# A change to a kernel

A Trainium2 kernel in raw Bass. Each change is traced through the code before it is run; then its result is given, and at the end why.

## The inputs

From the reference program:

~~~python
kernel_name = 'mk_xattn_ffn_d2_seqx_r4_5df01b'
~~~

The reference program's inputs, by name, type and shape:

~~~text
x: float32 [2, 1024, 256]
ctx_1024: float32 [2, 154, 256]
mask_SxS2_fk1: float32 [1024, 154]
L0_xattn_Wq: float32 [256, 256]
L0_xattn_bq: float32 [256]
L0_xattn_Wk: float32 [256, 256]
L0_xattn_bk: float32 [256]
L0_xattn_Wv: float32 [256, 256]
L0_xattn_bv: float32 [256]
L0_ffn_w_router: float32 [16, 256]
L0_ffn_gate_up_proj: float32 [16, 256, 1024]
L0_ffn_down_proj: float32 [16, 512, 256]
L0_ffn_w_gate: float32 [512, 256]
L0_ffn_w_up: float32 [512, 256]
L0_ffn_w_down: float32 [256, 512]
L1_xattn_fm_w: float32 [16, 16]
L1_xattn_fm_b: float32 [16]
L1_xattn_fc_w: float32 [256, 512]
L1_xattn_fc_b: float32 [256]
L1_ffn_centroids: float32 [64, 256]
L1_ffn_expert_biases: float32 [64]
L1_ffn_Ws_up: float32 [256, 128]
L1_ffn_Ws_down: float32 [128, 256]
L1_ffn_W_up: float32 [64, 256, 128]
L1_ffn_W_down: float32 [64, 128, 256]
~~~

## The kernel

This version passes the check below. Parts that the changes do not touch are left out, as marked.

~~~python
import math
from contextlib import ExitStack
import concourse.bass as bass
from concourse import mybir
F32 = mybir.dt.float32
F16 = mybir.dt.float16
I32 = mybir.dt.int32
U32 = mybir.dt.uint32
ALU = mybir.AluOpType
ACT = mybir.ActivationFunctionType
X_AXIS = mybir.AxisListType.X
P = 128
# ... lines 13 to 15 left out
def build(nc, x, ctxT, mask, WqT, bq, Wk, bk, Wv, bv, w_routerT, gate_up, down, w_gateT, w_upT, w_downT,
          fm_wT, fm_b, fc_wT, fc_b, centroidsT, expert_biases, Ws_up, Ws_down, W_up, W_down, out):
    TOK, D = x.shape
# ... lines 19 to 21 left out
    KC = D // P
# ... lines 23 to 27 left out
    E1, _, F1 = W_up.shape
# ... lines 29 to 36 left out
    NX1 = 192
    assert NX0 >= E0 - 1 + TOK // P and NX1 >= E1 - 1 + TOK * TOP1 // P
    RING = 8
    GROUPS0, GROUPS1 = COLS0 // RING, NX1 // RING
# ... lines 41 to 48 left out
    AHEAD = 16
    HELD = 24
# ... lines 51 to 53 left out
    with ctx:
# ... lines 55 to 58 left out
        for shared, names in (
# ... lines 60 to 69 left out
            ("query1_psum", ("xn3T_ps", "qf_ps")),
            ("norm3_steps", ("x2", "stats3", "mv3", "var3", "xn3", "x2b")),
            ("norm4_steps", ("x3", "stats4", "mv4", "var4", "xn4")),
            ("router1_steps", ("hs1", "biased", "best1", "rep1", "sel1", "sig_d1", "place1", "sig1")),
            ("weights1_steps", ("w_exp1", "w_sig", "w_sel", "w_sum")),
            ("shares1_steps", ("w_sume", "w_inv")),
            ("keys1_steps", ("key1", "sel_sum1", "slots1", "slot1")),
            ("places1_psum", ("count1_ps", "end1_ps", "expert1_ps", "row1_ps")),
            ("places1_steps", ("count1", "ntiles1", "tiles1", "start1", "began1", "active1", "origin1", "first1", "shift1",
                               "row1", "row_of1", "expert_of1")),
            ("gates1_steps", ("idx_y", "w_col")),
            ("route_psum", ("count_ps", "base_ps", "end_ps", "row_ps")),
            ("route_steps", ("count", "ntiles", "end", "key_all", "key", "slot_i", "hi_i", "hi", "lo_", "lo")),
        ):
            for i, name in enumerate(names):
                STEPS[name] = (shared, i + 1, len(names))
        def tiles0(k):
            return (NX0 - k + RING - 1) // RING
        def turns0(n):
            return RING - 1 if isinstance(n, int) and n == GROUPS0 - 1 else RING
        LATER = {}
        for k in range(RING):
            LATER[f"x1_in{k}"] = (f"rows_out{k}", 16 * tiles0(k))
        for i in range(4):
            LATER[f"sums_in{i}"] = (f"w0_in{i}", 32 * ((NX0 - i + 3) // 4))
        for i, (name, loads) in enumerate((("ctx_in", NB + 6), ("mask_in", 1), ("ffn0_in", 4), ("small1_in", 6))):
# ... lines 96 to 103 stand in the diff
            name = LATER[name][0] if name in LATER else name
            if name not in sems:
                sems[name] = ctx.enter_context(nc.semaphore(name))
            return sems[name]
        def nth(name, n):
            if name in LATER:
                return n + LATER[name][1]
            if name not in STEPS:
# ... lines 112 to 117 stand in the diff
        ident = sb("ident", [P, P])
        tri = sb("tri", [P, P], F16)
        triinc = sb("triinc", [P, P], F16)
        ones16 = sb("ones16", [P, P], F16)
        ones_row = sb("ones_row", [1, P])
        iota16 = sb("iota16", [P, NX1], F16)
        step128 = sb("step128", [P, NT])
        token_id = sb("token_id", [P, NT])
        neg_half = sb("neg_half", [P, NT])
        stats = sb("stats", [P, 6])
        mv_all = sb("mv_all", [P, NT, 2])
        rstd_all = sb("rstd_all", [P, NT])
        mv = sb("mv", [P, 2])
        var_eps = sb("var_eps", [P, 1])
        rstd = sb("rstd", [P, 1])
        stats4 = sb("stats4", [P, 6])
        mv4 = sb("mv4", [P, 2])
        var4 = sb("var4", [P, 1])
        rstd4 = sb("rstd4", [P, 1])
        small = sb("small", [P, 64])
        yg_odd = sb("yg_odd", [P, D])
        rank = sb("rank", [P, NT, E0])
        sel = sb("sel", [P, NT, E1], F16)
        weight = sb("weight", [P, NT, E1])
        sel_sum = sb("sel_sum", [P, E1], F16)
        tiles_of = sb("tiles_of", [P, 6])
        tiles16 = sb("tiles16", [P, 1 + P], F16)
        ended = sb("ended", [P, NX1], F16)
# ... lines 146 to 152 left out
        expert_of = sb("expert_of", [1, NX1], I32)
# ... lines 154 to 158 left out
        pos1 = sb("pos1", [1, NX1])
# ... lines 160 to 162 left out
        row_of = sb("row_of", [1, NX1], I32)
        w_col = sb("w_col", [P, AHEAD])
        idx_y = sb("idx_y", [P, AHEAD], I32)
# ... lines 166 to 184 left out
        R = sb("R", [P, E1 * KC * P + E1 * D])
# ... lines 186 to 217 left out
        msk = r(TPB, S2)
        xn1, xn1T, s0, p0, p0T = r(D), r(KC, P), r(S2), r(2, P), r(2, P)
        xn2, xn2T, xs0 = r(D), r(KC, P), r(D)
        th0, a0, h0 = r(F0), r(F0), r(FC0, P)
        g0, y0 = r(RING, D), r(RING, D)
        x0T, sg0, e0T = r(2, KC, P), r(2, F0), r(2, FC0, P)
        key0 = r(NT, E0)
        head_at = r(HG, SL)
        one_lo0 = r(4 * P // 2).bitcast(F16).rearrange("p (k n) -> p k n", k=4)
        one_hi0 = r(4 * COLS0 // 2).bitcast(F16).rearrange("p (k n) -> p k n", k=4)
        NUP = E1 * KC * F1
        w_up1 = R[:, 0:NUP].rearrange("p (e c f) -> p e c f", e=E1, c=KC)
        w_dn1 = R[:, NUP:NUP + E1 * D].rearrange("p (e d) -> p e d", e=E1)
        LATE = 24
        r = carver(R, NUP + (E1 - LATE) * D)
        prob = r(2, S2 * HG)
        probT, leftT = r(2, HG, P), r(2, P)
        yg_even, xn3, xn3T, qf = r(D), r(D), r(KC, P), r(2, NG, P)
        ofT, oT, inv_wide = r(NG, P), r(NG, P), r(NH, FD)
        th1, hs1T = r(P), r(P)
        q = carver(Q)
        kbd, vb, vl = q(NB, NH, S2), q(NB, NH, FD), q(NB, NH, FD)
        fcw, wsu, wsd, cen = q(NG, D), q(KC, F1), q(D), q(KC, E1)
        fcb, ebb = q(D), q(E1)
        fm2, fmr, fmc, fmk = q(2, P), q(P), q(1), q(1)
        xn4T = q(KC, P)
# ... lines 244 to 250 stand in the diff
        def bank(b):
            return PS[:, b, :]
        x_t = x.rearrange("(t p) d -> p t d", p=P)
        out_t = out.rearrange("(t p) d -> t p d", p=P)
# ... lines 255 to 260 stand in the diff
                body(t)
            body(NT - 1)
        def group_loop(eng, groups, body):
            body(0)
            with eng.Fori(1, groups - 1, 1) as n:
                body(n)
            body(groups - 1)
        def xn4(t):
            return pay[:, t % PAY, 0:D]
        def yg(u):
            return yg_odd[:, :] if u % 2 else yg_even
        def row(ap, t):
            return ap[:, bass.ts(t, 1), :].rearrange("p a d -> p (a d)")
        @block.sync
        def _(sp):
            for b in range(NB):
                sp.dma_start(cT[:, b], chunks(ctxT[b])).then_inc(S("ctx_in"), 16)
            for dst, src in ((wk, Wk), (wq, WqT), (wv, Wv)):
                sp.dma_start(dst, chunks(src)).then_inc(S("ctx_in"), 16)
            sp.dma_start(bkc, bk).then_inc(S("ctx_in"), 16)
            sp.dma_start(bqc, bq).then_inc(S("ctx_in"), 16)
            sp.dma_start(bvb, bv.partition_broadcast(P)).then_inc(S("ctx_in"), 16)
            sp.dma_start(msk, mask.rearrange("(t p) k -> p t k", p=P)).then_inc(S("mask_in"), 16)
            for dst, src in ((wr, w_routerT), (wg, w_gateT), (wu, w_upT), (wd, w_downT)):
                sp.dma_start(dst, chunks(src)).then_inc(S("ffn0_in"), 16)
            for dst, src in ((fcw, fc_wT), (wsu, Ws_up), (cen, centroidsT)):
# ... lines 287 to 303 left out
            def load0(n, k):
# ... lines 305 to 307 left out
                if some(j - WB + 1):
                    sp.wait_ge(S("dn0"), j - WB + 1)
                e = sp.value_load(expert_of[0:1, bass.ts(j, 1)], min_val=0, max_val=E0 - 1)
                gu, dn = expert_w[k % WB]
                sp.dma_start(gu, gate_up[bass.ts(e, 1), :, :].rearrange("a (c p) f -> p (a c) f", p=P)).then_inc(S(f"w0_in{k % WB}"), 16)
                sp.dma_start(dn, down[bass.ts(e, 1), :, :].rearrange("a (c p) f -> p (a c) f", p=P)).then_inc(S(f"w0_in{k % WB}"), 16)
            def out0(n, k):
                sp.wait_ge(S("y0"), n * RING + k + 1)
                sp.dma_start(routed0[bass.ts(n * RING + k, P), :], y0[:, k]).then_inc(S(f"rows_out{k}"), 16)
# ... lines 317 to 326 left out
                out0(GROUPS0 - 1, k)
            sp.wait_ge(S("y0"), NX0)
            for k in range(RING):
                sp.wait_ge(S(f"rows_out{k}"), 16 * tiles0(k))
                sp.wait_ge(S(f"rows_in{k}"), 16 * GROUPS0)
            sp.wait_ge(S("setup1_done"), 1)
            EB = 8
            for i in range(2):
                sp.wait_ge(S(f"yg{i}"), 16)
            for e in range(0, E1, EB):
                for c in range(KC):
                    sp.dma_start(w_up1[:, e:e + EB, c], W_up[e:e + EB, c * P:(c + 1) * P].rearrange("e p f -> p e f")).then_inc(S("w1_in"), 16)
            for e in range(0, E1, EB):
                if e == E1 - LATE:
                    sp.wait_ge(S("o_ps"), NG * NT)
                if e == E1 - EB:
                    sp.wait_ge(S("attention1_done"), 1)
                sp.dma_start(w_dn1[:, e:e + EB], W_down[e:e + EB].rearrange("e f d -> f e d")).then_inc(S("w1_in"), 16)
            sp.wait_ge(S("row_of1"), nth("row_of1", 1))
            for j in range(NX1):
                if j % RING == 0:
                    _, at = nc.values_load_multi_w_load_instructions(row_of[0:1, j:j + RING], engines=(sp.engine,), min_val=0, max_val=E1 * QROWS - P,
                                                                     skip_runtime_bounds_check_because="the row names whole tiles of the regions alone")
                if j == 0:
                    for i in range(PAY):
                        sp.wait_ge(S(f"queued{i}"), 16 * TOP1 * (NT // PAY))
# ... lines 353 to 359 stand in the diff
                sp.wait_ge(S(f"placed{k}"), nth(f"placed{k}", 16 * (NX1 // RING)))
            for t in range(NT):
                if t >= SUMS:
                    sp.wait_ge(S("final"), t - SUMS + 1)
                sp.dma_start(sums1[:, t % SUMS], routed1[DUMPS + t * P * TOP1:DUMPS + (t + 1) * P * TOP1, :].rearrange("(p k) d -> p k d", k=TOP1)).then_inc(S(f"sums_in{t % SUMS}"), 16)
            sp.wait_ge(S("out_stored"), 16 * NT)
        def route_totals(pe, E, L):
            pe.wait_ge(S("sel_total"), L + 1)
            pe.matmul(bank(0)[0:E, 0:1], sel_sum[:, 0:E], ones16[:, 0:1], start=True, stop=True).then_inc(S("count_ps"), 1)
        def route_bases(pe, E, L):
            pe.wait_ge(S("tiles"), 2 * (L + 1))
            pe.matmul(bank(1)[:, 0:E], tiles16[0:E, 1:1 + P], tri[0:E, 0:E], start=True, stop=True).then_inc(S("base_ps"), 1)
            pe.matmul(bank(2)[0:E, 0:1], triinc[0:E, 0:E], tiles16[0:E, 0:1], start=True, stop=True).then_inc(S("end_ps"), 1)
        def route_row(pe, E, NX, L):
            pe.wait_ge(S("ended"), L + 1)
            pe.matmul(bank(3)[0:1, 0:NX], ones16[0:E, 0:1], ended[0:E, 0:NX], start=True, stop=True).then_inc(S("row_ps"), 1)
        def scalar_makes(k, L):
            return L == 1 and k % 2 == 1
        def route_vector(dve, key, one_lo, one_hi, E, NX, per, L):
            n = NT * per
            dve.wait_ge(S("count_ps"), nth("count_ps", L + 1))
            dve.tensor_copy(tiles_of[0:E, 0:1], bank(0)[0:E, 0:1]).then_inc(S("count"), 1)
            dve.wait_ge(S("count"), nth("count", L + 1))
            dve.tensor_scalar(small[0:E, 0:NT], step128[0:E, :], tiles_of[0:E, 0:1], 0.0, ALU.is_lt, ALU.add,
                              accum_out=tiles_of[0:E, 1:2]).then_inc(S("ntiles"), 1)
            dve.wait_ge(S("ntiles"), nth("ntiles", L + 1))
            dve.tensor_copy(tiles16[0:E, 0:1], tiles_of[0:E, 1:2]).then_inc(S("tiles"), 1)
            dve.tensor_scalar(tiles16[0:E, 1:1 + P], ones16[0:E, :], tiles_of[0:E, 1:2], None, ALU.mult).then_inc(S("tiles"), 1)
            dve.wait_ge(S("base_ps"), nth("base_ps", L + 1))
            dve.tensor_scalar(base[:, 0:E], bank(1)[:, 0:E], float(P), 1.0, ALU.mult, ALU.add).then_inc(S("base"), 1)
# ... lines 390 to 396 left out
            dve.tensor_tensor(key, key, sel[:, :, 0:E], ALU.mult).then_inc(S("key"), 1)
# ... lines 398 to 412 left out
            dve.tensor_scalar(slot_lo[:, 0:n], slot_hi[:, 0:n], -float(P), -1.0, ALU.mult, ALU.add).then_inc(S("lo_"), 1)
# ... lines 414 to 416 left out
            def pair4(i, t=None):
                for k in range(4):
# ... lines 419 to 421 left out
                    if not scalar_makes(k, L):
                        dve.tensor_scalar(one_lo[:, k, :], iota16[:, 0:P], slot_lo[:, bass.ts(m, 1)], None, ALU.is_equal).then_inc(S("one_lo"), 1)
                    tok = token_id[:, bass.ts(m if t is None else t, 1)]
                    dve.tensor_scalar(one_hi[:, k, 0:NX], iota16[:, 0:NX], slot_hi[:, bass.ts(m, 1)], tok, ALU.is_equal, ALU.mult).then_inc(S("one_hi"), 1)
# ... lines 426 to 440 left out
        def _(pe):
# ... lines 442 to 466 left out
            def xn1_T(u):
# ... lines 468 to 470 left out
                for c in range(KC):
                    i = pe.transpose(bank(0)[:, c * P:(c + 1) * P], xn1[:, c * P:(c + 1) * P], ident[:, :])
# ... lines 473 to 480 left out
            def probs0_T(u):
# ... lines 482 to 484 left out
                for c in range(2):
                    i = pe.transpose(bank(2)[:, c * P:(c + 1) * P], p0[:, c, :], ident[:, :])
# ... lines 487 to 494 left out
            def xn2_T(u):
# ... lines 496 to 498 left out
                for c in range(KC):
                    i = pe.transpose(bank(4)[:, c * P:(c + 1) * P], xn2[:, c * P:(c + 1) * P], ident[:, :])
# ... lines 501 to 521 left out
            def down0(t, half):
                if half == 0:
                    pe.wait_ge(S("h0"), nth("h0", t + 1))
                    pe.wait_ge(S("rank0"), nth("rank0", t + 1))
                for f in range(half * FC0 // 2, (half + 1) * FC0 // 2):
                    i = pe.matmul(bank(7)[:, 0:D], h0[:, f, :], wd[:, f, :], start=(f == 0), stop=(f == FC0 - 1))
                if half == 1:
# ... lines 529 to 586 left out
            def keep_clock(n, b=3):
                for _ in range(n):
                    pe.matmul(bank(b)[:, 0:P], ident[:, :], ident[:, :], start=True, stop=True)
# ... lines 590 to 607 left out
            def x0_T(n, k):
# ... lines 609 to 611 left out
                if some(j - 1):
                    pe.wait_ge(S("x0T"), j - 1)
                for c in range(KC):
                    i = pe.transpose(bank(4 + p)[:, c * P:(c + 1) * P], g0[:, k, c * P:(c + 1) * P], ident[:, :])
                i.then_inc(S("x0T_ps"), 1)
            def gate_up0(n, k):
# ... lines 618 to 620 left out
                pe.wait_ge(S("x0T"), j + 1)
                if some(j - 1):
                    pe.wait_ge(S("e0T"), j - 1)
                for half in range(2):
                    for f in range(FC0):
                        for c in range(KC):
                            at = half * F0 + f * P
                            i = pe.matmul(bank(2 * half + p)[:, f * P:(f + 1) * P], expert_w[k % WB][0][:, c, at:at + P], x0T[:, p, c, :], start=(c == 0), stop=(c == KC - 1))
                    i.then_inc(S("eg0_ps" if half == 0 else "eu0_ps"), 1)
            def expert_down0(n, k):
                j = n * RING + k
                p = k % 2
                pe.wait_ge(S("e0T"), j + 1)
                if some(j - 1):
                    pe.wait_ge(S("y0"), j - 1)
                for f in range(FC0):
                    i = pe.matmul(bank(6 + p)[:, 0:D], e0T[:, p, f, :], expert_w[k % WB][1][:, f, :], start=(f == 0), stop=(f == FC0 - 1))
                i.then_inc(S("dn0"), 1)
# ... lines 639 to 659 left out
            pe.wait_ge(S("sg0x"), NX0)
            pe.wait_ge(S("x0T"), NX0)
            pe.wait_ge(S("y0"), NX0)
# ... lines 663 to 671 left out
            def xn3_T(u):
# ... lines 673 to 677 left out
                for c in range(KC):
                    i = pe.transpose(bank(5)[:, c * P:(c + 1) * P], xn3[:, c * P:(c + 1) * P], ident[:, :])
# ... lines 680 to 697 left out
            def probs1_T(t, g):
# ... lines 699 to 703 left out
                for h in range(HG):
                    i = pe.transpose(bank(4)[:, h * P:(h + 1) * P], prob[:, p].rearrange("p (k h) -> p h k", h=HG)[:, h, 0:P], ident[:, :])
# ... lines 706 to 712 left out
                pe.transpose(bank(5)[0:SL * HG, 0:P], prob[:, p, P * HG:S2 * HG], ident[:, :]).then_inc(S("leftT_ps"), 1)
# ... lines 714 to 727 left out
            def inv_T(t):
# ... lines 729 to 732 left out
                for g in range(NG):
                    i = pe.transpose(bank(7)[:, g * P:(g + 1) * P], inv_wide[:, HG * g:HG * (g + 1), :].rearrange("p h v -> p (h v)"), ident[:, :])
# ... lines 735 to 740 left out
            def xn4_T(t):
                pe.wait_ge(S("xn4"), nth("xn4", t + 1))
                for c in range(KC):
                    i = pe.transpose(bank(7)[:, c * P:(c + 1) * P], xn4(t)[:, c * P:(c + 1) * P], ident[:, :])
# ... lines 745 to 807 left out
            keep_clock(5)
            shared1(t - 1)
            ranks1(t - 1)
            keep_clock(2)
            inv_T(t)
            keep_clock(4)
            project(t)
            keep_clock(12)
            xn4_T(t)
            keep_clock(2)
            logits1(t)
            keep_clock(8)
            shared1(t)
            ranks1(t)
            keep_clock(4)
            pe.wait_ge(S("sel_total"), 2)
            pe.matmul(bank(0)[0:E1, 0:1], sel_sum[:, 0:E1], ones16[:, 0:1], start=True, stop=True).then_inc(S("count1_ps"), 1)
            keep_clock(2)
            pe.wait_ge(S("tiles1"), nth("tiles1", 1))
            pe.matmul(bank(1)[0:E1, 0:1], triinc[0:E1, 0:E1], tiles16[0:E1, 0:1], start=True, stop=True).then_inc(S("end1_ps"), 1)
            keep_clock(3)
            pe.wait_ge(S("active1"), nth("active1", 1))
            pe.matmul(bank(2)[:, 0:NX1], expert_rep[:, :], active1[0:E1, :], start=True, stop=True).then_inc(S("expert1_ps"), 1)
            pe.wait_ge(S("shift1"), nth("shift1", 1))
            pe.matmul(bank(0)[0:1, 0:NX1], tiles_of[0:E1, 3:4], active1[0:E1, :], start=True, stop=True).then_inc(S("row1_ps"), 1)
            def x1_T(j):
# ... lines 834 to 876 stand in the diff
                n = NT // 4
                if i == 1:
                    act.wait_ge(S("x_in"), 16)
                    act.wait_ge(S("ctx_in"), 16 * (NB + 6))
                act.dma_start(X[:, n * i:n * i + n, :], x_t[:, n * i:n * i + n, :]).then_inc(S("x_in"), 16)
            for b in range(NB):
                for m in range(KC):
                    act.wait_ge(S("qk_ps"), KC * b + m + 1)
                    act.activation(qk[:, b, m, :], bank(4 + 2 * b + m)[:, 0:S2], ACT.Copy, scale=QS).then_inc(S("qk"), 1)
            for b in range(NB):
                act.wait_ge(S("bqk_ps"), b + 1)
                act.activation(bqk[0:1, b, :], bank(b)[0:1, 0:S2], ACT.Copy, scale=QS).then_inc(S("bqk"), 1)
            def xn1_T(u):
                act.wait_ge(S("xn1T_ps"), nth("xn1T_ps", u + 1))
                if some(u):
                    act.wait_ge(S("s0_ps"), nth("s0_ps", u))
                act.activation(xn1T.rearrange("p c n -> p (c n)"), bank(0)[:, 0:D], ACT.Copy).then_inc(S("xn1T"), 1)
            def probs0(u):
                act.wait_ge(S("nm0"), nth("nm0", u + 1))
                if some(u):
                    act.wait_ge(S("p0T_ps"), nth("p0T_ps", u))
                if some(u):
                    act.wait_ge(S("rinv0"), nth("rinv0", u))
                act.activation(p0.rearrange("p c n -> p (c n)")[:, 0:S2], s0, ACT.Exp, bias=nm0[:, :], accum_out=rsum[:, :]).then_inc(S("p0"), 1)
            def probs0_T(u):
# ... lines 902 to 904 left out
                act.activation(p0T.rearrange("p c n -> p (c n)"), bank(2)[:, 0:2 * P], ACT.Copy).then_inc(S("p0T"), 1)
            def xn2_T(u):
# ... lines 907 to 909 left out
                act.activation(xn2T.rearrange("p c n -> p (c n)"), bank(4)[:, 0:D], ACT.Copy).then_inc(S("xn2T"), 1)
            def score0(t):
# ... lines 912 to 914 left out
                act.activation(sg_e[:, 0:1], best[:, 0:1], ACT.Exp, scale=-1.0).then_inc(S("sg0"), 1)
            def gate0(t):
# ... lines 917 to 919 left out
                act.activation(th0, bank(5), ACT.Tanh, scale=0.5).then_inc(S("th0"), 1)
# ... lines 921 to 941 left out
            act.activation(fmc, bank(0)[:, 0:1], ACT.Copy).then_inc(S("fmc"), 1)
# ... lines 943 to 964 left out
            def x0_T(n, k):
                j = n * RING + k
                act.wait_ge(S("x0T_ps"), j + 1)
                if some(j - 1):
                    act.wait_ge(S("eu0_ps"), j - 1)
                act.activation(x0T[:, k % 2].rearrange("p c n -> p (c n)"), bank(4 + k % 2)[:, 0:D], ACT.Copy).then_inc(S("x0T"), 1)
            def silu0(n, k):
                j = n * RING + k
                act.wait_ge(S("eg0_ps"), j + 1)
                if some(j - 1):
                    act.wait_ge(S("e0T"), j - 1)
                act.activation(sg0[:, k % 2], bank(k % 2), ACT.Silu).then_inc(S("sg0x"), 1)
# ... lines 977 to 985 left out
            def xn3_T(u):
# ... lines 987 to 989 left out
                act.activation(xn3T.rearrange("p c n -> p (c n)"), bank(5)[:, 0:D], ACT.Copy).then_inc(S("xn3T"), 1)
# ... lines 991 to 1003 left out
            def probs1_T(t, g):
# ... lines 1005 to 1007 left out
                act.activation(leftT[0:SL * HG, g % 2], bank(5)[0:SL * HG, 0:P], ACT.Copy).then_inc(S("leftT"), 1)
            def xn4_T(t):
                act.wait_ge(S("xn4T_ps"), nth("xn4T_ps", t + 1))
                act.activation(xn4T.rearrange("p c n -> p (c n)"), bank(7)[:, 0:D], ACT.Copy).then_inc(S("xn4T"), 1)
            def oT_out(t):
# ... lines 1013 to 1015 left out
                act.activation(oT.rearrange("p g n -> p (g n)"), bank(6), ACT.Copy).then_inc(S("oT"), 1)
            def logits1(t):
# ... lines 1018 to 1020 left out
                act.activation(th1, bank(7)[:, E1:E1 + P], ACT.Tanh, scale=0.5).then_inc(S("th1"), 1)
                act.activation(row(weight, t), bank(7)[:, 0:E1], ACT.Exp, scale=-1.0).then_inc(S("aff"), 1)
# ... lines 1023 to 1028 left out
                probs1(t, 2)
                if t + 1 < NT:
                    features(t + 1)
                probs1_T(t, 1)
                probs1(t, 3)
                probs1_T(t, 2)
                if t + 1 < NT:
                    probs1(t + 1, 0)
                probs1_T(t, 3)
                if t >= 1:
                    xn4_T(t - 1)
                    logits1(t - 1)
                if t + 1 < NT:
                    probs1(t + 1, 1)
            for b in range(1, NB):
                key_exps(b)
                value_exps(b)
            xn3_T(0)
            features(0)
            for b in range(1, NB):
                left_exps(b)
            probs1(0, 0)
            probs1(0, 1)
            for t in range(NT):
                attention1(t)
            oT_out(NT - 1)
# ... lines 1055 to 1083 stand in the diff
        @block.vector
        def _(dve):
            dve.memset(ones16[:, :], 1.0).then_inc(S("dve_const"), 1)
            dve.memset(ones_row[:, :], 1.0).then_inc(S("dve_const"), 1)
            dve.memset(neg_half[:, :], -0.5).then_inc(S("neg_half"), 1)
            dve.memset(fm2, 0.0).then_inc(S("zeroed"), 1)
            dve.memset(pads[:, :], 0.0).then_inc(S("pads_made"), 1)
            dve.memset(p0, 0.0).then_inc(S("dve_const"), 1)
            dve.memset(v0[:, :, 1, :], 0.0).then_inc(S("dve_const"), 1)
            dve.memset(sel_sum[:, :], 0.0).then_inc(S("dve_const"), 1)
            def stats1(i):
                dve.wait_ge(S("x_in"), 16 if i == 0 else 64)
                part = range(NT // 4 * i, NT // 4 * (i + 1))
                for t in part:
                    dve.bn_stats(weight[:, t, 0:6], X[:, t, :]).then_inc(S("stats1"), 1)
                for t in part:
                    dve.wait_ge(S("stats1"), t + 1)
                    dve.bn_aggr(mv_all[:, t, :], weight[:, t, 0:6]).then_inc(S("mv1"), 1)
                dve.wait_ge(S("mv1"), part[-1] + 1)
                dve.tensor_scalar(rstd_all[:, part[0]:part[-1] + 1], mv_all[:, part[0]:part[-1] + 1, 1], LN_EPS, None, ALU.add).then_inc(S("var1"), 1)
            dve.wait_ge(S("dve_const"), 5)
            dve.wait_ge(S("ctx_in"), 16 * (NB + 6))
            for b in range(NB):
                for m in range(KC):
                    dve.wait_ge(S("kT_ps"), KC * b + m + 1)
                    dve.tensor_scalar(kT[:, b, m, :], bank(2 * b + m)[:, 0:S2], bkc[:, m:m + 1], None, ALU.add).then_inc(S("kT"), 1)
            stats1(0)
            dve.wait_ge(S("rstd1"), 1)
            def norm1(u):
                if some(u):
                    dve.wait_ge(S("xn1T_ps"), nth("xn1T_ps", u))
                dve.tensor_scalar(xn1, row(X, u), row(mv_all, u)[:, 0:1], rstd_all[:, bass.ts(u, 1)], ALU.subtract, ALU.mult).then_inc(S("xn1"), 1)
            def softmax0(u, m):
# ... lines 1117 to 1119 left out
                dve.scalar_tensor_tensor(s0, row(msk, m), MASKED, bank(1)[:, 0:S2], ALU.mult, ALU.add).then_inc(S("s0"), 1)
                dve.wait_ge(S("s0"), nth("s0", u + 1))
                dve.tensor_reduce(nm0[:, :], s0, X_AXIS, ALU.max, negate=True).then_inc(S("nm0"), 1)
            def residual1(u):
# ... lines 1124 to 1127 left out
                dve.scalar_tensor_tensor(row(X, u), bank(3)[:, 0:D], rinv[:, :], row(X, u), ALU.mult, ALU.add).then_inc(S("x1"), 1)
# ... lines 1129 to 1138 left out
            def norm_apply(t, name, dst):
                dve.wait_ge(S("rstd" + name), t + 1)
                dve.tensor_scalar(dst, row(X, t), mv[:, 0:1], rstd[:, :], ALU.subtract, ALU.mult).then_inc(S("xn" + name), 1)
# ... lines 1142 to 1145 left out
            def router0(t):
# ... lines 1147 to 1169 left out
                dve.tensor_scalar(xs0, xn2, sg_d[:, 1:2], None, ALU.mult).then_inc(S("xs0"), 1)
# ... lines 1171 to 1174 left out
            def gated0(t):
                dve.wait_ge(S("th0"), nth("th0", t + 1))
                dve.scalar_tensor_tensor(a0, th0, 1.0, bank(5), ALU.add, ALU.mult).then_inc(S("ha0"), 1)
            def hidden0(t):
# ... lines 1179 to 1182 left out
                dve.scalar_tensor_tensor(h0.rearrange("p c n -> p (c n)"), a0, 0.5, bank(6), ALU.mult, ALU.mult).then_inc(S("h0"), 1)
# ... lines 1184 to 1226 left out
            for a in range(2):
                i = dve.tensor_scalar(fmv[:, a, :, 1, :], fmv[:, a, :, 0, :], -1.0, None, ALU.mult)
            fmrv = fmr[0:1, :].rearrange("p (h s e) -> p h s e", s=2, e=HD)
            dve.tensor_scalar(fmrv[:, :, 1, :], fmrv[:, :, 1, :], -1.0, None, ALU.mult).then_inc(S("fm_row"), 1)
# ... lines 1231 to 1239 left out
            def own_left(b):
                dve.wait_ge(S("vl"), b + 1)
                dve.wait_ge(S("head_of"), 1)
                for h in range(HG):
                    own = vl[0:SL * HG, b, :, :].rearrange("p (g h) v -> p g h v", h=HG)[:, :, h, :]
                    dve.tensor_scalar(own, own, head_of[0:SL * HG, h:h + 1], None, ALU.mult).then_inc(S("vl_own"), 1)
            own_left(0)
            def hidden_x0(n, k):
                j = n * RING + k
                p = k % 2
                dve.wait_ge(S("sg0x"), j + 1)
                dve.wait_ge(S("eu0_ps"), j + 1)
                if some(j - 1):
                    dve.wait_ge(S("dn0"), j - 1)
                dve.tensor_tensor(e0T[:, p].rearrange("p c n -> p (c n)"), sg0[:, p], bank(2 + p), ALU.mult).then_inc(S("e0T"), 1)
            def out_x0(n, k):
                j = n * RING + k
                dve.wait_ge(S("dn0"), j + 1)
                if some(16 * n):
                    dve.wait_ge(S(f"rows_out{k}"), 16 * n)
                dve.tensor_copy(y0[:, k], bank(6 + k % 2)[:, 0:D]).then_inc(S("y0"), 1)
# ... lines 1261 to 1297 left out
            def heads(t):
# ... lines 1299 to 1302 left out
                dve.tensor_tensor(ofT.rearrange("p g n -> p (g n)"), oT.rearrange("p g n -> p (g n)"), bank(7), ALU.mult).then_inc(S("of"), 1)
# ... lines 1304 to 1315 left out
            def norm4(t):
# ... lines 1317 to 1319 left out
                dve.tensor_scalar(xn4(t), row(X, t), mv4[:, 0:1], rstd4[:, :], ALU.subtract, ALU.mult).then_inc(S("xn4"), 1)
            def router1(t):
# ... lines 1322 to 1326 left out
                dve.scalar_tensor_tensor(hs1T, th1, 1.0, bank(7)[:, E1:E1 + P], ALU.add, ALU.mult).then_inc(S("hs1"), 1)
# ... lines 1328 to 1344 left out
            def back_end1(t):
                dve.wait_ge(S("rank1_ps"), nth("rank1_ps", t + 1))
                dve.scalar_tensor_tensor(row(X, t), bank(7)[:, 0:D], 0.5, row(X, t), ALU.mult, ALU.add).then_inc(S("x3s"), 1)
                if some(t):
                    dve.wait_ge(S("slots1"), nth("slots1", t))
                dve.tensor_tensor(keys1[:, :], bank(7)[:, D:D + E1], row(sel, t), ALU.mult).then_inc(S("key1"), 1)
# ... lines 1351 to 1427 left out
            dve.scalar_tensor_tensor(active1[0:E1, :], iota16[0:E1, :], bank(1)[0:E1, 0:1], began1[0:E1, :], ALU.is_lt, ALU.mult).then_inc(S("active1"), 1)
            dve.tensor_tensor(origin, region0[:, :], count, ALU.add).then_inc(S("origin1"), 1)
            step("origin1")
            dve.scalar_tensor_tensor(first, bank(1)[0:E1, 0:1], -float(P), origin, ALU.mult, ALU.add).then_inc(S("first1"), 1)
            step("first1")
            dve.tensor_scalar(shift, first, FAR + P, None, ALU.add).then_inc(S("shift1"), 1)
            step("row1_ps")
            dve.tensor_tensor(row_at[0:1, :], bank(0)[0:1, 0:NX1], pos1[:, :], ALU.add).then_inc(S("row1"), 1)
            step("row1")
            dve.tensor_scalar(row_of[:, :], row_at[0:1, :], 0.0, None, ALU.max).then_inc(S("row_of1"), 1)
            dve.tensor_copy(expert_of[:, :], bank(2)[0:1, 0:NX1]).then_inc(S("expert_of1"), 1)
            step("expert_of1")
            def weight_sum(t):
                dve.tensor_scalar(row(weight, t), row(weight, t), 1.0, None, ALU.add).then_inc(S("w_exp1"), 1)
                dve.wait_ge(S("w_exp1"), nth("w_exp1", t + 1))
                dve.reciprocal(row(weight, t), row(weight, t)).then_inc(S("w_sig"), 1)
                dve.wait_ge(S("w_sig"), nth("w_sig", t + 1))
                dve.tensor_tensor(row(weight, t), row(weight, t), row(sel, t), ALU.mult).then_inc(S("w_sel"), 1)
                dve.wait_ge(S("w_sel"), nth("w_sel", t + 1))
                dve.tensor_reduce(rstd_all[:, t:t + 1], row(weight, t), X_AXIS, ALU.add).then_inc(S("w_sum"), 1)
            def shares():
                dve.wait_ge(S("w_sum"), nth("w_sum", NT))
                dve.tensor_scalar(rstd_all[:, :], rstd_all[:, :], 1e-8, None, ALU.add).then_inc(S("w_sume"), 1)
                dve.wait_ge(S("w_sume"), nth("w_sume", 1))
                dve.reciprocal(rstd_all[:, :], rstd_all[:, :]).then_inc(S("w_inv"), 1)
            def places(j, e):
                k, a = j % RING, j % AHEAD
                dve.wait_ge(S(f"x1_in{k}"), nth(f"x1_in{k}", 16 * (j // RING + 1)))
                if j >= AHEAD:
                    dve.wait_ge(S(f"placed{k}"), nth(f"placed{k}", 16 * (j // RING - 1)))
# ... lines 1458 to 1490 stand in the diff
            dve.wait_ge(S("w_inv"), nth("w_inv", 1))
            for t in range(NT):
                dve.wait_ge(S(f"sums_in{t % SUMS}"), nth(f"sums_in{t % SUMS}", 16 * (t // SUMS + 1)))
                part = sums1[:, t % SUMS]
                for i, k in enumerate((TOP1 // 2, TOP1 // 4, TOP1 // 8)):
                    dve.tensor_tensor(part[:, 0:k], part[:, 0:k], part[:, k:2 * k], ALU.add).then_inc(S("summed"), 1)
                    dve.wait_ge(S("summed"), 3 * t + i + 1)
                dve.scalar_tensor_tensor(X[:, t, :], part[:, 0], rstd_all[:, t:t + 1], X[:, t, :], ALU.mult, ALU.add).then_inc(S("final"), 1)
        @block.gpsimd
        def _(pool):
            pool.memset(ident[:, :], 0.0).then_inc(S("pool_const"), 1)
            pool.memset(tri[:, :], 0.0).then_inc(S("pool_const"), 1)
            pool.memset(triinc[:, :], 0.0).then_inc(S("pool_const"), 1)
            pool.memset(head_at, 0.0).then_inc(S("pool_const"), 1)
            pool.wait_ge(S("pool_const"), 4)
            pool.affine_select(out=head_at, in_=head_at, compare_op=ALU.not_equal, fill=1.0, base=0, pattern=[[-1, HG], [-HG, SL]], channel_multiplier=1).then_inc(S("pool_const"), 1)
            pool.affine_select(out=ident[:, :], in_=ident[:, :], compare_op=ALU.not_equal, fill=1.0, base=0, pattern=[[-1, P]], channel_multiplier=1).then_inc(S("pool_const"), 1)
            pool.affine_select(out=tri[:, :], in_=tri[:, :], compare_op=ALU.is_ge, fill=1.0, base=0, pattern=[[-1, P]], channel_multiplier=1).then_inc(S("pool_const"), 1)
            pool.affine_select(out=triinc[:, :], in_=triinc[:, :], compare_op=ALU.is_gt, fill=1.0, base=0, pattern=[[-1, P]], channel_multiplier=1).then_inc(S("pool_const"), 1)
            pool.iota(iota16[:, :], pattern=[[1, NX1]], base=0, channel_multiplier=0, allow_small_or_imprecise_dtypes=True).then_inc(S("pool_const"), 1)
            pool.iota(step128[:, :], pattern=[[P, NT]], base=0, channel_multiplier=0, allow_small_or_imprecise_dtypes=True).then_inc(S("pool_const"), 1)
            pool.iota(token_id[:, :], pattern=[[P, NT]], base=0, channel_multiplier=1, allow_small_or_imprecise_dtypes=True).then_inc(S("pool_const"), 1)
            pool.wait_ge(S("pool_const"), 11)
            pool.sem_inc(S("consts"), 1)
            pool.memset(key_l[:, :], float(P + 1)).then_inc(S("keys_const"), 1)
            pool.memset(key_r[:, :], 1.0).then_inc(S("keys_const"), 1)
            pool.iota(pos1[:, :], pattern=[[P, NX1]], base=-int(FAR), channel_multiplier=0, allow_small_or_imprecise_dtypes=True).then_inc(S("pool_const1"), 1)
# ... lines 1518 to 1547 left out
            def gathers(i, L, src, dst, before):
                for s in range(2):
                    n = i * 2 + s
                    for k in range(RING):
                        if some(n * 16 + 16 * (before - 1)):
                            pool.wait_ge(S(f"rows_in{k}"), n * 16 + 16 * (before - 1))
                    pool.tensor_copy(idx8[:, s, :], token_of[:, bass.ts(n, RING)]).then_inc(S(f"idx{L}"), 1)
                    pool.wait_ge(S(f"idx{L}"), n + 1)
                    for k in range(RING):
# ... lines 1557 to 1559 left out
                        pool.indirect_dma_start(out=dst[:, k, :], out_offset=None, in_=src,
                                                in_offset=bass.IndirectOffsetOnAxis(ap=idx8[:, s, k:k + 1], axis=0)).then_inc(S(f"rows_in{k}"), 16)
# ... lines 1562 to 1568 left out
            def gather_y0(u):
                if u >= 2:
                    pool.wait_ge(S("x2"), nth("x2", u - 1))
                pool.indirect_dma_start(out=yg(u), out_offset=None, in_=routed0, in_offset=bass.IndirectOffsetOnAxis(ap=slot_i[:, u:u + 1], axis=0)).then_inc(S(f"yg{u % 2}"), 16)
            def queue_rows(t, at, count):
                pool.wait_ge(S("slot1"), nth("slot1", t + 1))
                pool.wait_ge(S("sig1"), nth("sig1", t + 1))
                for k in range(at, at + count):
                    pool.indirect_dma_start(out=queue1, out_offset=bass.IndirectOffsetOnAxis(ap=slot1[:, t * TOP1 + k:t * TOP1 + k + 1], axis=0),
# ... lines 1578 to 1611 left out
            for j in range(NX1):
                k, a = j % RING, j % AHEAD
                pool.wait_ge(S(f"y1_{j % 2}"), nth(f"y1_{j % 2}", j // 2 + 1))
                pool.indirect_dma_start(out=routed1, out_offset=bass.IndirectOffsetOnAxis(ap=idx_y[:, a:a + 1], axis=0),
                                        in_=y1[:, k], in_offset=None).then_inc(S(f"placed{k}"), 16)
# ... lines 1617 to 1649 left out
~~~

## The check

Each version is built for the chip and then run in the instruction-level simulator with its race detector on. The run must end, and the outputs must be finite and agree with the reference within bounds. A version can fail by a data race, a semaphore race, a deadlock, NaN or inf, wrong values, a read of memory that it has not written, or a refusal by the build. The simulator fills memory that was never written with NaN and refuses most reads of bytes that still belong to an earlier tile. The race detector takes semaphore waits and drains, with what follows from them, as order. Queue order serves between TensorE's matmuls and transposes, except in the row-tile case below; on another engine it does not order a compute instruction's write after an earlier compute instruction's read, whatever the distance. It also counts as data races, when nothing orders them, two engines on one PSUM bank and 32-partition quadrant, reads included; two matmuls from different row tiles of one tiling mode into one bank and quadrant; and two Pool instructions in which different Q7 cores both read or both write the same 16 partitions, the cores being counted from each operand's start partition. A wait on an engine's compute instruction covers its earlier compute instructions. Most reads of SBUF or PSUM bytes last written under another tensor's name are refused, padding included.

## Change 1, to the kernel above

~~~diff
--- before.py
+++ after.py
@@ -96,8 +96,7 @@
             LATER[f"sums_in{4 + i}"] = (name, 16 * loads)
         for k in range(RING):
             LATER[f"placed{k}"] = (f"rows_in{k}", 16 * GROUPS0)
-        for name, before in (("x1T_ps", "x0T_ps"), ("x1T", "x0T"), ("up1_ps", "eg0_ps"), ("w_now", "sg0x"), ("h1T", "e0T"),
-                             ("dn1_ps", "dn0"), ("y1_1", "y0")):
+        for name, before in (("x1T", "x0T"), ("w_now", "sg0x"), ("h1T", "e0T"), ("step1", "dn0"), ("y1_1", "y0")):
             LATER[name] = (before, NX0)
         def S(name):
             name = STEPS[name][0] if name in STEPS else name
@@ -112,6 +111,13 @@
                 return n
             _, step, steps = STEPS[name]
             return n * steps + (step - steps)
+        BEHIND = 3
+        def step_of_x(j):
+            return 1 if j < BEHIND else j - BEHIND + 2
+        def step_of_up(j):
+            return j + 2
+        def step_of_down(j):
+            return j + BEHIND + 2
         def some(n):
             return not (isinstance(n, int) and n <= 0)
         X = sb("X", [P, NT, D])
@@ -244,7 +250,7 @@
         pay = q(PAY, XW)
         q = carver(Q)
         g1, y1 = q(RING, XW), q(RING, D)
-        x1T, w_now, h1T = q(2, KC, P), q(2, KC, F1), q(4, P)
+        x1T, w_now, h1T = q(BEHIND, KC, P), q(BEHIND, KC, F1), q(4, P)
         active1, began1, row_at = q(NX1), q(NX1), q(NX1)
         sums1 = R[:, 0:SUMS * TOP1 * D].rearrange("p (n k d) -> p n k d", n=SUMS, k=TOP1)
         PS = ctx.enter_context(nc.psum_tensor("PS", [P, 8, BANK], F32))
@@ -255,6 +261,13 @@
         block = ctx.enter_context(nc.Block())
         def chunks(a):
             return a.rearrange("(c p) n -> p c n", p=P)
+        def x1_bank(j):
+            return bank((0, 1, 4)[j % BEHIND])
+        def up1_bank(j):
+            half = j // 2 % 2
+            return bank(2 + j % 2)[:, half * P:(half + 1) * P]
+        def down1_bank(j):
+            return bank(5 + j % BEHIND)[:, 0:D]
         def tile_loop(eng, body):
             body(0)
             with eng.Fori(1, NT - 1, 1) as t:
@@ -353,7 +366,7 @@
                     sp.wait_ge(S("pads_in"), 16 * NT)
                 k = j % RING
                 if j >= RING:
-                    sp.wait_ge(S("x1T_ps"), nth("x1T_ps", j - RING + 1))
+                    sp.wait_ge(S("step1"), nth("step1", step_of_x(j - RING)))
                     sp.wait_ge(S("w_col"), nth("w_col", j - RING + 1))
                 sp.dma_start(g1[:, k, :], queue1[bass.ds(at[k], P), :]).then_inc(S(f"x1_in{k}"), 16)
             for k in range(RING):
@@ -834,43 +847,42 @@
                 k = j % RING
                 pe.wait_ge(S(f"x1_in{k}"), nth(f"x1_in{k}", 16 * (j // RING + 1)))
                 for c in range(KC):
-                    i = pe.transpose(bank(j % 2)[:, c * P:(c + 1) * P], g1[:, k, c * P:(c + 1) * P], ident[:, :])
-                i.then_inc(S("x1T_ps"), 1)
+                    i = pe.transpose(x1_bank(j)[:, c * P:(c + 1) * P], g1[:, k, c * P:(c + 1) * P], ident[:, :])
+                return i
             def experts(at):
                 _, e = nc.values_load_multi_w_load_instructions(expert_of[0:1, at:at + HELD], engines=(pe.engine,), min_val=0, max_val=E1 - 1,
                                                                 skip_runtime_bounds_check_because="the row names experts alone")
                 return list(e)
             def up1(j):
-                p = j % 2
                 pe.wait_ge(S("x1T"), nth("x1T", j + 1))
                 pe.wait_ge(S("w_now"), nth("w_now", j + 1))
-                if j >= 2:
-                    pe.wait_ge(S("h1T"), nth("h1T", j - 1))
                 for c in range(KC):
-                    i = pe.matmul(bank(2 + p)[:, 0:P], w_now[:, p, c, :], x1T[:, p, c, :], start=(c == 0), stop=(c == KC - 1))
-                i.then_inc(S("up1_ps"), 1)
+                    pe.matmul(up1_bank(j), w_now[:, j % BEHIND, c, :], x1T[:, j % BEHIND, c, :], start=(c == 0), stop=(c == KC - 1))
             def down1(j, e):
                 pe.wait_ge(S("h1T"), nth("h1T", j + 1))
-                if j >= 2:
-                    pe.wait_ge(S(f"y1_{j % 2}"), nth(f"y1_{j % 2}", j // 2))
-                pe.matmul(bank(6 + j % 2)[:, 0:D], h1T[:, j % 4, :], w_dn1[:, bass.ts(e, 1), :], start=True, stop=True).then_inc(S("dn1_ps"), 1)
+                if j >= BEHIND:
+                    b = j - BEHIND
+                    pe.wait_ge(S(f"y1_{b % 2}"), nth(f"y1_{b % 2}", b // 2 + 1))
+                return pe.matmul(down1_bank(j), h1T[:, j % 4, :], w_dn1[:, bass.ts(e, 1), :], start=True, stop=True)
             pe.wait_ge(S("expert_of1"), nth("expert_of1", 1))
             e = experts(0)
             keep_clock(6)
             pe.wait_ge(S(f"queued{PAY - 1}"), 16 * TOP1 * (NT // PAY))
             keep_clock(5)
-            x1_T(0)
-            x1_T(1)
+            for j in range(BEHIND):
+                i = x1_T(j)
+            i.then_inc(S("step1"), 1)
             pe.wait_ge(S("w1_in"), 16 * (E1 // 8) * (KC + 1))
-            for j in range(NX1 + 2):
+            for j in range(NX1 + BEHIND):
                 if j % HELD == HELD - 1 and j + 1 < NX1:
                     e += experts(j + 1)
                 if j < NX1:
                     up1(j)
-                if j + 2 < NX1:
-                    x1_T(j + 2)
-                if j >= 2:
-                    down1(j - 2, e[j - 2])
+                if j + BEHIND < NX1:
+                    i = x1_T(j + BEHIND)
+                if j >= BEHIND:
+                    i = down1(j - BEHIND, e[j - BEHIND])
+                i.then_inc(S("step1"), 1)
         @block.scalar
         def _(act):
             for i in range(4):
@@ -1055,29 +1067,27 @@
             xn4_T(NT - 1)
             logits1(NT - 1)
             def x1_T(j):
-                act.wait_ge(S("x1T_ps"), nth("x1T_ps", j + 1))
-                act.activation(x1T[:, j % 2].rearrange("p c n -> p (c n)"), bank(j % 2)[:, 0:D], ACT.Copy).then_inc(S("x1T"), 1)
+                act.wait_ge(S("step1"), nth("step1", step_of_x(j)))
+                act.activation(x1T[:, j % BEHIND].rearrange("p c n -> p (c n)"), x1_bank(j)[:, 0:D], ACT.Copy).then_inc(S("x1T"), 1)
             def silu1(j):
-                act.wait_ge(S("up1_ps"), nth("up1_ps", j + 1))
-                if j >= 4:
-                    act.wait_ge(S("dn1_ps"), nth("dn1_ps", j - 3))
-                act.activation(h1T[:, j % 4, :], bank(2 + j % 2)[:, 0:P], ACT.Silu).then_inc(S("h1T"), 1)
+                act.wait_ge(S("step1"), nth("step1", step_of_up(j)))
+                act.activation(h1T[:, j % 4, :], up1_bank(j), ACT.Silu).then_inc(S("h1T"), 1)
             def out_x1(j):
                 k = j % RING
-                act.wait_ge(S("dn1_ps"), nth("dn1_ps", j + 1))
+                act.wait_ge(S("step1"), nth("step1", step_of_down(j)))
                 act.wait_ge(S("w_col"), nth("w_col", j + 1))
                 if j >= RING:
                     act.wait_ge(S(f"placed{k}"), nth(f"placed{k}", 16 * (j // RING)))
-                act.activation(y1[:, k], bank(6 + j % 2)[:, 0:D], ACT.Copy, scale=w_col[:, j % AHEAD:j % AHEAD + 1]).then_inc(S("y1_0"), 1)
-            x1_T(0)
-            x1_T(1)
-            for j in range(NX1 + 2):
+                act.activation(y1[:, k], down1_bank(j), ACT.Copy, scale=w_col[:, j % AHEAD:j % AHEAD + 1]).then_inc(S("y1_0"), 1)
+            for j in range(BEHIND):
+                x1_T(j)
+            for j in range(NX1 + BEHIND):
                 if j < NX1:
                     silu1(j)
-                if j + 2 < NX1:
-                    x1_T(j + 2)
-                if j >= 2 and j % 2 == 0:
-                    out_x1(j - 2)
+                if j + BEHIND < NX1:
+                    x1_T(j + BEHIND)
+                if j >= BEHIND and (j - BEHIND) % 2 == 0:
+                    out_x1(j - BEHIND)
             for t in range(NT):
                 act.wait_ge(S("final"), t + 1)
                 act.dma_start(out_t[t], X[:, t, :]).then_inc(S("out_stored"), 16)
@@ -1458,33 +1468,34 @@
                 dve.tensor_scalar(idx_y[:, a:a + 1], g1[:, k, bass.ds(e + (D + E1), 1)].bitcast(I32), dump_at[:, k:k + 1], None, ALU.max).then_inc(S("idx_y"), 1)
                 dve.tensor_copy(w_col[:, a:a + 1], g1[:, k, bass.ds(e + D, 1)]).then_inc(S("w_col"), 1)
             def weights_up(j, e):
-                if j >= 2:
-                    dve.wait_ge(S("up1_ps"), nth("up1_ps", j - 1))
-                dve.tensor_copy(w_now[:, j % 2].rearrange("p c f -> p (c f)"),
+                if j >= BEHIND:
+                    dve.wait_ge(S("step1"), nth("step1", step_of_up(j - BEHIND)))
+                dve.tensor_copy(w_now[:, j % BEHIND].rearrange("p c f -> p (c f)"),
                                 w_up1[:, bass.ts(e, 1)].rearrange("p o c f -> p (o c f)")).then_inc(S("w_now"), 1)
             def out_x1(j):
                 k = j % RING
-                dve.wait_ge(S("dn1_ps"), nth("dn1_ps", j + 1))
+                dve.wait_ge(S("step1"), nth("step1", step_of_down(j)))
                 if j >= RING:
                     dve.wait_ge(S(f"placed{k}"), nth(f"placed{k}", 16 * (j // RING)))
                 dve.wait_ge(S("w_col"), nth("w_col", j + 1))
-                dve.tensor_scalar(y1[:, k], bank(6 + j % 2)[:, 0:D], w_col[:, j % AHEAD:j % AHEAD + 1], None, ALU.mult).then_inc(S("y1_1"), 1)
+                dve.tensor_scalar(y1[:, k], down1_bank(j), w_col[:, j % AHEAD:j % AHEAD + 1], None, ALU.mult).then_inc(S("y1_1"), 1)
             def experts(at):
                 _, e = nc.values_load_multi_w_load_instructions(expert_of[0:1, at:at + HELD], engines=(dve.engine,), min_val=0, max_val=E1 - 1,
                                                                 skip_runtime_bounds_check_because="the row names experts alone")
                 return list(e)
             e = experts(0)
             dve.wait_ge(S("w1_in"), 16 * (E1 // 8) * (KC + 1))
-            weights_up(0, e[0])
-            for j in range(NX1 + 3):
+            for j in range(BEHIND - 1):
+                weights_up(j, e[j])
+            for j in range(NX1 + BEHIND + 1):
+                if j % HELD == HELD - BEHIND + 1 and j + BEHIND - 1 < NX1:
+                    e += experts(j + BEHIND - 1)
+                if j + BEHIND - 1 < NX1:
+                    weights_up(j + BEHIND - 1, e[j + BEHIND - 1])
+                if j > BEHIND and (j - BEHIND - 1) % 2 == 1:
+                    out_x1(j - BEHIND - 1)
                 if j < NX1:
-                    places(j, e[j % HELD])
-                    if j % HELD == HELD - 1 and j + 1 < NX1:
-                        e = experts(j + 1)
-                if j + 1 < NX1:
-                    weights_up(j + 1, e[(j + 1) % HELD])
-                if j >= 3 and j % 2 == 0:
-                    out_x1(j - 3)
+                    places(j, e[j])
                 if j % 10 == 9 and j // 10 < NT:
                     weight_sum(j // 10)
             shares()
~~~

### Trace

1. Hunks in order.
- LATER: drops `x1T_ps`, `up1_ps`, `dn1_ps`; adds `step1` on semaphore `dn0`, offset NX0.
- Adds BEHIND = 3, `step_of_x`, `step_of_up` (j+2), `step_of_down` (j+5).
- `x1T`, `w_now` grow from 2 to 3 slots in Q.
- New banks: `x1_bank` (0, 1, 4), `up1_bank` (bank 2 + j%2, column half j//2%2), `down1_bank` (5, 6, 7).
- SP: ring reload waits on `step1`.
- PE: one `step1` increment per trip on `i`; `up1` loses its `h1T` wait; `down1` waits `y1_{b%2}` for b = j-3.
- ACT: waits moved to `step1`; `silu1` loses its `dn1_ps` wait; lag 3.
- DVE: waits moved to `step1`; `e` accumulates; `places` moves to the end of a trip.

2. Count of `step1`. The prologue x1_T(0..2) gives 1. PE trip j gives j+2, for j = 0..194, ending at 196. Is `i` new on every trip? Trips 0 to 2: j+3 < 192, so `i` is the last transpose of x1_T(j+3). Trips 3 to 194: `i` is the matmul of `down1(j-3)`. In both cases `i` is the last PE instruction of the trip, and a wait on it covers earlier ones. x1_T(j), j ≥ 3, runs in trip j-3: value j-1 = `j - BEHIND + 2`. up1(j): j+2. down1(j) in trip j+3: j+5; the last, down1(191), gives 196. All three formulas match. `dn0` had one incrementer (PE), reaching NX0, and PE stays the only one.

3. x1 banks 0, 1, 4. PE writes x1_bank(j+3) in trip j; ACT read it in x1_T(j). `up1(j)` waits `x1T` ≥ j+1 earlier in that trip, which closes the overwrite. First use of bank 4: the last printed readers are attention-phase copies. On ACT, `probs1_T` precedes `xn4_T(NT - 1)` and `logits1(NT - 1)` in the queue; PE's `logits1(t)` consumes `xn4T`. The waits themselves lie in omitted lines. PE also waits `expert_of1`, which covers DVE's earlier reads of banks 0, 1, 2 and 7.

4. `x1T` slots. ACT x1_T(j+3) writes slot j%3 after `step1` ≥ j+2, which covers up1(j), the reader of that slot. The first writes, j = 0..2, wait `step1` ≥ 1, as the first two did on `x1T_ps`.

5. Up banks 2 and 3. Does PE write a bank while ACT reads its other half? up1(j) writes bank 2 + j%2; the previous reader is silu1(j-2), and a different half of the same bank and quadrant still counts as a conflict. The removed wait was `h1T` ≥ j-1. PE's remaining `h1T` wait is in down1: trip j-1 runs down1(j-4), waiting `h1T` ≥ j-3, which covers silu1(j-4) only. So that line does not close silu1(j-2). Another ACT wait is `x1T` ≥ j+1 in up1(j). ACT's x1_T(j) stands in ACT trip j-3, after silu1(j-3) and before silu1(j-2). It covers silu1(j-3), not silu1(j-2).

6. Is there a path through DVE? up1(j) waits `w_now` ≥ j+1. weights_up(j) stands in DVE trip j-2 and waits `step1` ≥ step_of_up(j-3) = j-1, a PE event. Earlier DVE waits: out_x1(j-7) in trip j-3 or out_x1(j-8) in trip j-4, on `step1` and `placed`; `places` on `x1_in` and `placed`. `placed{k}` follows Pool's wait on `y1_0` for a tile at least 8 earlier, far behind silu1(j-2). `x1_in` follows SP's waits on `step1` and DVE's `w_col`. None reaches silu1(j-2).

7. Path through `y1_0`: before up1(j), PE ran down1(j-4) in trip j-1, waiting on out_x1(j-7). ACT's out_x1(b) is in ACT trip b+3 = j-4, after silu1(j-4). That is also too early.

8. Numbers for the first case, j = 2. silu1(0) waits `step1` ≥ 2 (end of PE trip 0) and reads bank 2, columns 0:128. up1(2) writes bank 2, half 2//2%2 = 1, columns 128:256, all 128 partitions. PE's waits between trip 0 and up1(2): up1(1) `x1T` ≥ 2, `w_now` ≥ 2; x1_T(4) `x1_in4`; up1(2) `x1T` ≥ 3, `w_now` ≥ 3. ACT's x1_T(2) is in the prologue, before silu1(0) in its queue. `w_now` ≥ 3 is weights_up(2), DVE trip 0, with no `step1` wait since 2 < BEHIND. No down1 runs before trip 3. So silu1(0) is not ordered before up1(2). Is up1(2) ordered before silu1(0)? silu1(0) waits only for 2, while up1(2) is covered by 4. The two are unordered. The Trainium skill, "PSUM — Partial Sum Buffer", states that a different address in the same bank and quadrant still collides, and the check counts two engines on one bank and quadrant as a data race. The same holds for j = 100 (bank 2, half 0, against silu1(98), half 1) and j = 191 (bank 3).

9. `h1T` slots. silu1(j) overwrites slot j%4, read by down1(j-4) in trip j-1, value j+1. Its wait `step1` ≥ j+2 exceeds that, so dropping `dn1_ps` is safe.

10. Down banks 5, 6, 7. down1(j) reuses the bank of j-3 and waits `y1_{b%2}` ≥ b//2+1: j = 3 waits `y1_0` ≥ 1, j = 4 waits `y1_1` ≥ 1. ACT handles even tiles 0..190; DVE handles odd tiles, with the last in trip 195 = out_x1(191). Each bank has one reader per use.

11. Deadlock? PE trip j needs out_x1(j-6): on ACT in trip j-3, needing `step1` ≥ j-1, reached after PE trip j-3; on DVE in trip j-2, after weights_up(j), needing j-1. `w_col` ≥ b+1 comes from places(b), DVE trip b, ahead of trip b+4. SP load j needs `step1` ≥ j-9 and places(j-8); PE needs load j+3 in trip j, needing places(j-5). places(j) for j ≥ 16 needs placed tile j-16. No cycle forms.

12. Expert lists. DVE loads at j = 22: `experts(24)`, just before weights_up(24); last at j = 166: `experts(168)`, giving 192 entries; j = 190 fails 192 < 192. PE reads e[j-3], loaded in time. Register use is near the former level; the total cannot be formed here.

13. Space. Q's second carve grows by KC·P + KC·F1 words; the size of Q and the `carver` are in omitted lines. New views stay under the names Q and PS, and `w_now` slot 2 is written by weights_up(2) before up1(2) reads it. Its overwrite is guarded by step_of_up(j-3).

14. Weighing. The counts, slot reuses and remaining banks close. The bank conflict of step 8 lacks an ordering path on every schedule, and first arises at up1(2) against silu1(0) on bank 2. A build refusal from Q overflow or registers is possible but not shown by the printed lines. The forecast is a data race on PSUM bank 2.

Verdict before the run: it fails with a data race (chance of passing: 7 in 100).

### Result

The version failed with a data race.

~~~text
PsumBankConflict: PSUM bank conflict (core 0): Activation READ(PS) and the earlier PE WRITE(PS) both use PSUM bank 2, partitions 0-31, and nothing orders them: the earlier instruction is PE instruction #2713 and engine Activation is only synchronized with PE instructions through #2707.
Prior Instruction I-5984 :  PE Matmult out=[dt.float32@PS_set+1152:[[4096, 128], [1, 128]]] in=[dt.float32@Q_set+5760:[[11264, 128], [1, 128]], dt.float32@Q_set+6528:[[11264, 128], [1, 128]]] start_tensor_calc=False stop_tensor_calc=True tile_size=(128, 128) tile_position=(0, 0) 
Current Instruction I-10924 : ACT Activation wait:S[dn0]>=33 out=[dt.float32@Q_set+6656:[[11264, 128], [1, 128]]] in=[dt.float32@PS_set+1024:[[4096, 128], [1, 128]], 0, 1, 0] func=ActivationFunctionType.Silu  update:S[e0T]++1
~~~

## Trying a fix

Step 8 found it: PS+1024 is read by `silu1(0)` (`dn0` >= 33), PS+1152 written by `up1(2)`, both in bank 2. PE must again wait for `silu1(j - 2)` before `up1(j)`; the banks of x1 and down leave none spare.

~~~diff
--- before.py
+++ after.py
@@ -857,4 +857,6 @@
                 pe.wait_ge(S("x1T"), nth("x1T", j + 1))
                 pe.wait_ge(S("w_now"), nth("w_now", j + 1))
+                if j >= 2:
+                    pe.wait_ge(S("h1T"), nth("h1T", j - 1))
                 for c in range(KC):
                     pe.matmul(up1_bank(j), w_now[:, j % BEHIND, c, :], x1T[:, j % BEHIND, c, :], start=(c == 0), stop=(c == KC - 1))
~~~

The wait for `h1T` >= j-1 puts `silu1(j - 2)`, the last reader of that bank, before `up1(j)`. It brings no cycle: `silu1(j - 2)` needs `step1` >= j, reached at the end of PE trip j-2. The lag of three and the single counter stay. A later fault in ring reuse or expert registers could still show, but the printed waits close those paths. Chance of passing: 88 in 100.

The patched version passed the check.

The run confirms that the wait orders `up1(j)` after `silu1(j - 2)` and that no further fault shows; the patched version was not run on a chip. The patch cures the fault. It gives up the overlap that the column halves were meant to allow. Of the forecast's "the printed waits close those paths", the expert registers are no matter of waits; the build settles them.

## Why change 1 failed

The rule comes from the message and from the Trainium skill, "PSUM — Partial Sum Buffer": two engines on one bank and quadrant need an order, even at disjoint columns. A chip would be harmed when the two overlap: the page reports `PSUM_COLLISION` and wrong read data (not run).

The trace in hindsight. Step 5 found the missing order on silu1(j-2), and step 8 decided the case. One clause of step 3 is false: the last printed reader of bank 4 is the ACT copy `x0_T` of the first expert loop, not an attention-phase copy, and the printed line of ACT's `probs1_T` reads bank 5. This did not bear on the result. The run reached the simulator, which settles the doubts of steps 12 to 14 about a build refusal over Q space or registers. Step 3 rested on left-out lines for the first use of bank 4, step 13 on the unprinted size of Q, and "Register use is near the former level" in step 12 was a guess. The patched version passed, which bears out the slot reuse, counts and absence of a cycle in steps 2, 4 and 9 to 11.

To carry over. When a change drops a wait or puts two buffers into one PSUM bank, check that any two accesses by different engines to one bank and quadrant, reads included and at whatever columns, are still ordered one before the other. Find which instruction each remaining wait really covers from its place in the other engine's queue.
